# Startup schedule reworked across all five engines: batch 0 attention and batch 1 scores interleaved with the first threshold-search steps, with PSUM and load order changed to match

A Trainium2 kernel in raw Bass, reviewed for correctness before it was run.

## The reference

~~~python
import numpy as np
import jax
import jax.numpy as jnp
def _softmax(x, axis=-1):
    return jax.nn.softmax(x, axis=axis)
def _gelu(x):
    return jax.nn.gelu(x, approximate=True)
def _silu(x):
    return jax.nn.silu(x)
def _sigmoid(x):
    return jax.nn.sigmoid(x)
def _layernorm(x, axis=-1, eps=1e-05):
    m = jnp.mean(x, axis=axis, keepdims=True)
    v = jnp.var(x, axis=axis, keepdims=True)
    return (x - m) / jnp.sqrt(v + eps)
def _scatter_add(tgt, idx, src, axis=0):
    return tgt.at[idx].add(src)
def _segment_sum(src, seg, n):
    return jax.ops.segment_sum(src, seg, n)
kernel_name = 'mk_xattn_ffn_d1_seqx_r4_51acaf'
def setup_inputs(seed: int=0):
    np.random.seed(seed)
    _w = jnp.asarray
    def _rec_inputs():
        import jax
        import jax.numpy as jnp
        _rk = jax.random.key(seed)
        x = -0.0002928 + 1 * jax.random.normal(jax.random.fold_in(_rk, 1), (8, 512, 256), jnp.float32)
        _lenS = 512 - jax.random.randint(jax.random.fold_in(_rk, 7), (8,), 0, max(1, 512 // 4) + 1, jnp.int32)
        _lenS2 = 64 - jax.random.randint(jax.random.fold_in(_rk, 8), (8,), 0, max(1, 64 // 4) + 1, jnp.int32)
        _ctx_1024P = jax.random.normal(jax.random.fold_in(_rk, 11), (8, 16, 256), jnp.float32)
        _ctx_1024c = jax.random.dirichlet(jax.random.fold_in(_rk, 511), 0.3 * jnp.ones((16,), jnp.float32), (8, 64))
        _ctx_1024t = jnp.einsum('bsk,bkd->bsd', _ctx_1024c, _ctx_1024P)
        _ctx_1024t = _ctx_1024t * jax.lax.rsqrt(jnp.mean(jnp.square(_ctx_1024t)) + 1e-12) * 0.953939
        ctx_1024 = -1.39393e-06 + 0.999914 * (_ctx_1024t + 0.3 * jax.random.normal(jax.random.fold_in(_rk, 611), (8, 64, 256), jnp.float32))
        _validS = jnp.arange(512)[None, :] < _lenS[:, None]
        _validS2 = jnp.arange(64)[None, :] < _lenS2[:, None]
        _causal = jnp.tril(jnp.ones((512, 512), dtype=bool))
        mask_BxSxS2_ff1 = jnp.where(jnp.ones((8, 512, 64), dtype=bool), 1.0, 0.0).astype(jnp.float32)
        return (x, ctx_1024, mask_BxSxS2_ff1)
    x, ctx_1024, mask_BxSxS2_ff1 = _rec_inputs()
    def _L0_xattn_setup():
        import jax, jax.numpy as jnp
        import numpy as np
        B, S, D, H = (2, 512, 256, 16)
        DK = D // H
        key = jax.random.key(seed)
        ks = jax.random.split(key, 12)
        sc = 1.0 / np.sqrt(D)
        return {'target': jax.random.normal(ks[0], (B, S, D), jnp.float32), 'source': jax.random.normal(ks[1], (B, S, D), jnp.float32), 'memory': jax.random.normal(ks[2], (B, S, D), jnp.float32), 'mask': jnp.ones((B, S, S), jnp.float32), 'WQ': jax.random.normal(ks[3], (D, D), jnp.float32) * sc, 'bQ': jnp.zeros((D,), jnp.float32), 'WK': jax.random.normal(ks[4], (D, D), jnp.float32) * sc, 'bK': jnp.zeros((D,), jnp.float32), 'WV': jax.random.normal(ks[5], (D, D), jnp.float32) * sc, 'bV': jnp.zeros((D,), jnp.float32), 'Wp': jax.random.normal(ks[6], (D, D), jnp.float32) * sc, 'bp': jnp.zeros((D,), jnp.float32)}
    _L0_xattn_all = _L0_xattn_setup()
    _L0_xattn_in = {k: v for k, v in _L0_xattn_all.items() if k in ('WQ', 'bQ', 'WK', 'bK', 'WV', 'bV', 'Wp', 'bp')}
    del _L0_xattn_all
    def _L0_ffn_setup():
        import jax, jax.numpy as jnp
        import numpy as np
        NUM_EXPERTS = 8
        HIDDEN = 256
        D_FF = 1024
        SCALE = 0.8
        SPARSITY = 0.1
        def _perturb_attractive(w, scale=SCALE, sparsity=SPARSITY):
            a = jnp.abs(w)
            flat = a.ravel()
            n = flat.shape[0]
            k = max(1, int(n * sparsity / 2))
            s = jnp.sort(flat)
            thr_bot = s[k - 1]
            thr_top = s[n - k]
            tier = jnp.where(a >= thr_top, -1.0, jnp.where(a <= thr_bot, 1.0, 0.0))
            return w + scale * w * tier
        def _stack_expert_params(w):
            pw = _perturb_attractive(w)
            return jnp.concatenate([w[None], jnp.broadcast_to(pw, (NUM_EXPERTS - 1,) + w.shape)], axis=0)
        key = jax.random.key(seed)
        ks = jax.random.split(key, 6)
        B, S, H, F, E = (2, 512, HIDDEN, D_FF, NUM_EXPERTS)
        return {'x': jax.random.normal(ks[0], (B, S, H), dtype=jnp.float32), 'W1': jax.random.normal(ks[1], (H, F), dtype=jnp.float32) * (1.0 / np.sqrt(H)), 'b1': jax.random.normal(ks[2], (F,), dtype=jnp.float32) * 0.02, 'W2': jax.random.normal(ks[3], (F, H), dtype=jnp.float32) * (1.0 / np.sqrt(F)), 'b2': jax.random.normal(ks[4], (H,), dtype=jnp.float32) * 0.02, 'ln_gamma': jnp.ones((H,), dtype=jnp.float32), 'ln_beta': jnp.zeros((H,), dtype=jnp.float32), 'Wr': jax.random.normal(ks[5], (H, E), dtype=jnp.float32) * (1.0 / np.sqrt(H)), 'br': jnp.zeros((E,), dtype=jnp.float32)}
    _L0_ffn_all = _L0_ffn_setup()
    _L0_ffn_in = {k: v for k, v in _L0_ffn_all.items() if k in ('W1', 'b1', 'W2', 'b2', 'ln_gamma', 'ln_beta', 'Wr', 'br')}
    del _L0_ffn_all
    return {'x': x, 'ctx_1024': ctx_1024, 'mask_BxSxS2_ff1': mask_BxSxS2_ff1, 'L0_xattn_WQ': _L0_xattn_in['WQ'], 'L0_xattn_bQ': _L0_xattn_in['bQ'], 'L0_xattn_WK': _L0_xattn_in['WK'], 'L0_xattn_bK': _L0_xattn_in['bK'], 'L0_xattn_WV': _L0_xattn_in['WV'], 'L0_xattn_bV': _L0_xattn_in['bV'], 'L0_xattn_Wp': _L0_xattn_in['Wp'], 'L0_xattn_bp': _L0_xattn_in['bp'], 'L0_ffn_W1': _L0_ffn_in['W1'], 'L0_ffn_b1': _L0_ffn_in['b1'], 'L0_ffn_W2': _L0_ffn_in['W2'], 'L0_ffn_b2': _L0_ffn_in['b2'], 'L0_ffn_ln_gamma': _L0_ffn_in['ln_gamma'], 'L0_ffn_ln_beta': _L0_ffn_in['ln_beta'], 'L0_ffn_Wr': _L0_ffn_in['Wr'], 'L0_ffn_br': _L0_ffn_in['br']}
def reference(x, ctx_1024, mask_BxSxS2_ff1, L0_xattn_WQ, L0_xattn_bQ, L0_xattn_WK, L0_xattn_bK, L0_xattn_WV, L0_xattn_bV, L0_xattn_Wp, L0_xattn_bp, L0_ffn_W1, L0_ffn_b1, L0_ffn_W2, L0_ffn_b2, L0_ffn_ln_gamma, L0_ffn_ln_beta, L0_ffn_Wr, L0_ffn_br):
    import jax
    import jax.numpy as jnp
    def _L0_xattn_ref(target, source, memory, mask, WQ, bQ, WK, bK, WV, bV, Wp, bp):
        import jax, jax.numpy as jnp
        import numpy as np
        B, S, D, H = (2, 512, 256, 16)
        DK = D // H
        b = target.shape[0]
        Q = (target @ WQ + bQ).reshape(b, H, -1, DK)
        K = (source @ WK + bK).reshape(b, H, -1, DK)
        V = (memory @ WV + bV).reshape(b, H, -1, DK)
        scale = jnp.asarray(K.shape[-1], jnp.float32) ** 0.5
        QK_T = jnp.einsum('bhqd,bhkd->bhqk', Q, K)
        QK_T = QK_T * mask[:, None, :, :]
        attn = jax.nn.softmax(QK_T, axis=-1) / scale
        out = jnp.einsum('bhqk,bhkd->bhqd', attn, V)
        out = out.transpose(0, 2, 1, 3).reshape(b, -1, D)
        return out @ Wp + bp
    def _L0_ffn_ref(x, W1, b1, W2, b2, ln_gamma, ln_beta, Wr, br):
        import jax, jax.numpy as jnp
        import numpy as np
        NUM_EXPERTS = 8
        HIDDEN = 256
        D_FF = 1024
        SCALE = 0.8
        SPARSITY = 0.1
        def _perturb_attractive(w, scale=SCALE, sparsity=SPARSITY):
            a = jnp.abs(w)
            flat = a.ravel()
            n = flat.shape[0]
            k = max(1, int(n * sparsity / 2))
            s = jnp.sort(flat)
            thr_bot = s[k - 1]
            thr_top = s[n - k]
            tier = jnp.where(a >= thr_top, -1.0, jnp.where(a <= thr_bot, 1.0, 0.0))
            return w + scale * w * tier
        def _stack_expert_params(w):
            pw = _perturb_attractive(w)
            return jnp.concatenate([w[None], jnp.broadcast_to(pw, (NUM_EXPERTS - 1,) + w.shape)], axis=0)
        mu = jnp.mean(x, axis=-1, keepdims=True)
        var = jnp.mean(jnp.square(x - mu), axis=-1, keepdims=True)
        h = (x - mu) * jax.lax.rsqrt(var + 1e-05) * ln_gamma + ln_beta
        logits = jnp.einsum('bsh,he->bse', h, Wr) + br
        probs = jax.nn.softmax(logits, axis=-1)
        W1s = _stack_expert_params(W1)
        b1s = _stack_expert_params(b1)
        W2s = _stack_expert_params(W2)
        b2s = _stack_expert_params(b2)
        pre = jnp.einsum('bsh,ehf->besf', x, W1s) + b1s[None, :, None, :]
        act = jax.nn.gelu(pre)
        y = jnp.einsum('besf,efh->besh', act, W2s) + b2s[None, :, None, :]
        out = jnp.einsum('bse,besh->bsh', probs, y)
        return out
    x = x + _L0_xattn_ref(_layernorm(x, axis=-1), ctx_1024, ctx_1024, mask_BxSxS2_ff1, L0_xattn_WQ, L0_xattn_bQ, L0_xattn_WK, L0_xattn_bK, L0_xattn_WV, L0_xattn_bV, L0_xattn_Wp, L0_xattn_bp)
    x = x + _L0_ffn_ref(_layernorm(x, axis=-1), L0_ffn_W1, L0_ffn_b1, L0_ffn_W2, L0_ffn_b2, L0_ffn_ln_gamma, L0_ffn_ln_beta, L0_ffn_Wr, L0_ffn_br)
    return x
_drawn_inputs = setup_inputs
def setup_inputs(seed=0):
    import zlib
    import numpy as np
    out = dict(_drawn_inputs(seed))
    spreads = {'L0_xattn_bQ': (0.0, 0.1),
     'L0_xattn_bK': (0.0, 0.1),
     'L0_xattn_bV': (0.0, 0.442),
     'L0_xattn_bp': (0.0, 0.1),
     'L0_ffn_ln_gamma': (1.0, 0.6),
     'L0_ffn_ln_beta': (0.0, 0.8),
     'L0_ffn_br': (0.0, 0.8)}
    factors = {'L0_ffn_b1': 6.481, 'L0_ffn_b2': 3.768}
    for name, (base, spread) in spreads.items():
        noise = np.random.default_rng([zlib.crc32(name.encode()), seed]).standard_normal(out[name].shape)
        drawn = base * np.exp(spread * noise) if base else spread * noise
        out[name] = jnp.asarray(drawn.astype(out[name].dtype))
    for name, factor in factors.items():
        out[name] = (out[name] * factor).astype(out[name].dtype)
    return out
~~~

## The kernel before

This version passed the check below.

Parts that the change does not touch are left out, as marked.

~~~python
from contextlib import ExitStack
import concourse.bass as bass
from concourse import mybir
ALU = mybir.AluOpType
ACT = mybir.ActivationFunctionType
AX = mybir.AxisListType
F32 = mybir.dt.float32
F32R = mybir.dt.float32r
BF16 = mybir.dt.bfloat16
U16 = mybir.dt.uint16
U32 = mybir.dt.uint32
P = 128
EPS = 1e-5
SPARSITY = 0.1
SCALE = 0.8
BITS = (15, 16)
AHEAD = 3
class Signal:
    def __init__(self, handle, per):
        self.handle, self.per = handle, per
    def at(self, batch, count=None):
        return (batch + 1) * self.per + (self.per if count is None else count)
def build_program(nc, x, ctx_in, mask, WQ, bQ, WK, bK, WV, bV, Wp, bp,
                  W1, b1, W2, b2, gamma, beta, Wr, br, out):
    B, S, D = x.shape
    CT = ctx_in.shape[1]
    F = W1.shape[1]
    E = Wr.shape[1]
    H = 16
    DK = D // H
    NT = S // P
    DC = D // P
    FC = F // P
    HH = H // 2
    R = S // H
    C = S // R
    CC = C // NT
    G = H // 2
    VW = 2 * DK + 2
    KC = B * CT // P
    QG = 4
    HP = P // 2
# ... lines 43 to 46 left out
    SEARCH_N = [D * F, D * F, D * F, D * F, F, F, D, D]
    RANKS = [rank(n, s % 2 == 0) for s, n in enumerate(SEARCH_N)]
    NS = len(RANKS)
    WN = D * F // P
    ctx = ExitStack()
    def sb(name, shape, dt=F32):
        return ctx.enter_context(nc.sbuf_tensor(name, shape, dt))
    def sig(name, per=1):
        s = Signal(ctx.enter_context(nc.semaphore(name)), per)
        signals.append(s)
        return s
    def sem(name):
        return ctx.enter_context(nc.semaphore(name))
    signals = []
    key_of = [[0, 0, 1, 1], [0, 2, 1, 3]]
    ps_s, ps_l, ps_y, ps_m = (ctx.enter_context(nc.psum_tensor(f"ps_{n}", [P, 2, 512], F32)) for n in "slym")
    q_scr = nc.dram_tensor("q_scr", [2, B, H, DK, C, R], F32, kind="Internal").ap()
    v_scr = nc.dram_tensor("v_scr", [B, CT, D], F32, kind="Internal").ap()
    k_scr = nc.dram_tensor("k_scr", [B, CT, D], F32, kind="Internal").ap()
    kh_scr = nc.dram_tensor("kh_scr", [B, HP, 2 * QG * CT], F32, kind="Internal").ap()
    xt_scr = nc.dram_tensor("xt_scr", [B, P, DC * S], F32, kind="Internal").ap()
    acc_scr = nc.dram_tensor("acc_scr", [B, P, NT * (D + 1)], F32, kind="Internal").ap()
# ... lines 69 to 279 left out
    def after(b):
        return b + 1 if not isinstance(b, int) or b + 1 < B else b
    def three(eng, out_ap, a, b, first=True, last=True):
        eng.matmul(out_ap, a[0], b[0], start=first, stop=False)
        eng.matmul(out_ap, a[0], b[1], start=False, stop=False)
        return eng.matmul(out_ap, a[1], b[0], start=False, stop=last)
    def wait(eng, signal, batch, count=None):
        value = signal.at(batch, count)
        if not (isinstance(value, int) and value <= 0):
# ... lines 289 to 308 left out
    TURN = (BITS[0] - AHEAD) // 4
# ... lines 310 to 323 left out
    def _(sp):
# ... lines 325 to 332 left out
        def store_queries(b):
            for n, split in enumerate((q_hi, q_lo)):
                wait(sp, split, b)
                for m in range(DC):
                    sp.dma_start(q_scr[n, b].rearrange("h d c r -> (d c) h r")[m * P:(m + 1) * P],
                                 qn[n][:, m, :].rearrange("p (h r) -> p h r", r=R).bitcast(F32)).then_inc(q_out.handle, 16)
        def load_queries(b):
            wait(sp, q_out, b)
            wait(sp, s_product, b - 1)
            for n in range(2):
                sp.dma_start(qs[n * HP:(n + 1) * HP].bitcast(F32),
                             q_scr[n, b].rearrange("h d c r -> (h d) (c r)").rearrange("(m p) s -> p m s", p=HP)).then_inc(q_in.handle, 16)
        def load_context(b):
            wait(sp, s_product, b - 1)
            for n in range(2):
                for h in range(H // QG):
                    to = n * HP + DK * h
                    sp.dma_start(kbd[to:to + DK, :, :, h, :].rearrange("p n m k -> p (n m) k").bitcast(F32),
                                 kh_scr[b, DK * h:DK * h + DK].rearrange("p (n k) -> p n k", k=CT)).then_inc(k_in.handle, 16)
            wait(sp, s_masked, b - 1)
            load_mask(b)
            wait(sp, o_product, b - 1)
            for o in range(2):
                sp.dma_start(vbd[CT * o:CT * o + CT, :, DK * o:DK * o + DK],
                             v_scr[b].rearrange("t (c d) -> (t c) d", d=DK).rearrange("(g o k) d -> o k g d", k=CT, o=2)[o]).then_inc(v_in.handle, 16)
        def load_mask(b):
            for cc in range(CC):
                sp.dma_start(mk[cc * R:(cc + 1) * R], by_query(mask[b], cc)).then_inc(mask_in.handle, 16)
        def load_row(n, v):
            sp.dma_start(rows[:, n, :], v.rearrange("(a d) -> a d", a=1).to_broadcast([P, D])).then_inc(ld_row[n], 16)
        def store_keys(pair):
            sp.wait_ge(k_biased, 2 * pair + 2)
            sp.dma_start(k_scr.rearrange("b t d -> (b t) d").rearrange("(k p) d -> p k d", p=P)[:, 2 * pair:2 * pair + 2],
                         kvk[:, 2 * pair:2 * pair + 2]).then_inc(k_out[pair], 16)
        def load_turned_keys(pair, *batches):
            sp.wait_ge(k_out[pair], 16)
            for b in batches:
                sp.dma_start(kk[CT * (b % 2):CT * (b % 2) + CT, b // 2].rearrange("k (h d) -> k h d", d=DK),
                             k_scr[b].rearrange("t (c d) -> (t c) d", d=DK).rearrange("(h k) d -> k h d", k=CT)).then_inc(kk_in[pair], 16)
        with nc.allow_non_contiguous_dma(reason="small vectors laid out by partition"):
# ... lines 373 to 377 left out
            sp.dma_start(brow[0:FC], b1.rearrange("(c p) -> c p", p=P)).then_inc(ld_b, 16)
            sp.dma_start(brow[FC:FC + DC], b2.rearrange("(c p) -> c p", p=P)).then_inc(ld_b, 16)
            sp.dma_start(gam[:], gamma.rearrange("(c p) -> p c", p=P)).then_inc(ld_route, 16)
            sp.dma_start(bet[:], beta.rearrange("(c p) -> p c", p=P)).then_inc(ld_route, 16)
            sp.dma_start(wr[:], Wr.rearrange("(c p) e -> p c e", p=P)).then_inc(ld_route, 16)
            sp.dma_start(brb[:], br.rearrange("(a e) -> a e", a=1).to_broadcast([P, E])).then_inc(ld_route, 16)
        store_keys(0)
        load_x(1)
# ... lines 386 to 389 left out
        for m in range(DC):
            wait(sp, q_lo, 0, m + 1)
            sp.dma_start(q_scr[1, 0].rearrange("h d c r -> (d c) h r")[m * P:(m + 1) * P],
                         qn[1][:, m, :].rearrange("p (h r) -> p h r", r=R).bitcast(F32)).then_inc(q_out.handle, 16)
        sp.wait_ge(k_lo, 1)
        for half_rows in range(2):
            sp.dma_start(kh_scr[0].rearrange("p (n a o k) -> n o p a k", n=2, a=2, o=2)[1, half_rows],
                         kT[1][HP * half_rows:HP * half_rows + HP, :, 0:CT].bitcast(F32)).then_inc(kh_first, 16)
        sp.wait_ge(kh_first, 64)
        sp.wait_ge(eye_ready, 5)
        for h in range(H // QG):
            sp.dma_start(kbd[DK * h:DK * h + DK, :, :, h, :].rearrange("p n m k -> p (n m) k").bitcast(F32),
                         kh_scr[0, DK * h:DK * h + DK].rearrange("p (n k) -> p n k", k=CT)).then_inc(k_in.handle, 16)
        load_queries(0)
        sp.wait_ge(v_biased, KC)
        sp.dma_start(v_scr.rearrange("b t d -> (b t) d").rearrange("(k p) d -> p k d", p=P), kvv[:]).then_inc(v_out, 16)
        store_keys(1)
        load_x(2)
        sp.wait_ge(v_out, 16)
        for o in range(2):
            sp.dma_start(vbd[CT * o:CT * o + CT, :, DK * o:DK * o + DK],
                         v_scr[0].rearrange("t (c d) -> (t c) d", d=DK).rearrange("(g o k) d -> o k g d", k=CT, o=2)[o]).then_inc(v_in.handle, 16)
        load_turned_keys(1, 4, 5, 6, 7)
        store_queries(1)
        load_row(2, bp)
        load_residual(0)
        sp.dma_start(b2row[:, 0, :], b2.rearrange("(a d) -> a d", a=1).to_broadcast([P, D])).then_inc(ld_b2row, 16)
        load_queries(1)
        sp.wait_ge(kh_out, 16 * 8)
        load_context(1)
        sp.wait_ge(k_lo, 2)
        for n in range(2):
            for m in range(QG):
                half_rows = slice(HP * (m % 2), HP * (m % 2) + HP)
                sp.dma_start(kh_scr.rearrange("b p (n m k) -> n m p b k", n=2, m=QG)[n, m][:, 4:B],
                             kT[n][half_rows, m // 2, 4 * CT:].rearrange("p (b k) -> p b k", k=CT).bitcast(F32)).then_inc(kh_out, 16)
        wait(sp, x2T_ready, 0)
        sp.dma_start(xt_scr[0], x2T.rearrange("p c s -> p (c s)")).then_inc(x2T_out.handle, 16)
        sp.wait_ge(w_lo, 8)
        sp.wait_ge(key_lower, 2)
        wait(sp, x2_ready, 0)
        sp.dma_start(keep[:], x2[:]).then_inc(keep_in.handle, 16)
        sp.wait_ge(kh_out, 16 * 16)
        def put_expert(b):
            wait(sp, ex[0]["mixed"], b)
            sp.dma_start(acc_scr[b], acc[:].rearrange("p t d -> p (t d)")).then_inc(ex[0]["acc_io"].handle, 16)
        def body(i, rnd, last=False, turn=False):
            if not isinstance(i, int) or i + 2 < B:
                load_x(i + 2)
            load_residual(i)
# ... lines 440 to 488 left out
    def _(pe):
        def w_of(n, c, cols):
            return [w[:, n, c, cols] for w in wqp]
        def turn_queries_input(b, free=None):
# ... lines 493 to 497 left out
            mm.then_inc(xT_turned.handle, 1)
        def queries(b, to=ps_s, only=None):
            wait(pe, xT_hi, b)
            wait(pe, xT_lo, b)
            if to is ps_s:
                wait(pe, pT_ready, b - 1, 2)
            for m in (range(DC) if only is None else only):
# ... lines 505 to 507 left out
                mm.then_inc(q_product.handle, 1)
        def scores(b, j, m, first=False):
            if j == 0:
                wait(pe, q_in, b)
# ... lines 512 to 524 left out
            mm.then_inc(s_product.handle, 1)
        def turn_probs(b, j, last=False, to=ps_s):
            wait(pe, p_exp, b, j + 1)
            if j == 0 and to is ps_y:
# ... lines 529 to 538 left out
                wait(pe, pT_ready, b, j)
            for n in range(G):
                mm = pe.transpose(to[:, n // 4, (n % 4) * P:(n % 4 + 1) * P], sc[:, j, n * P:(n + 1) * P], ident[:])
            mm.then_inc(p_turned.handle, 1)
        def values(b, j):
            wait(pe, pT_ready, b, j + 1)
            if j == 0:
                wait(pe, v_in, b)
                wait(pe, r_step, b - 1, 2)
            else:
                wait(pe, o_norm, b, j)
            for n in range(G):
                mm = pe.matmul(ps_m[:, 0, n * VW:(n + 1) * VW], pT[:, j % 2, n * P:(n + 1) * P], vbd[:, n, :],
                               start=True, stop=True)
            mm.then_inc(o_product.handle, 1)
        def turn_output(b, to=ps_s):
            wait(pe, o_norm, b)
            wait(pe, pT_ready, b)
            if to is ps_l:
                pe.wait_ge(k_lo, 2)
            for c in range(DC):
                for t in range(NT):
                    mm = pe.transpose(to[:, c, t * P:(t + 1) * P], on[:, t, c * P:(c + 1) * P], ident[:])
            mm.then_inc(o_turned.handle, 1)
        def project(b, n, to=ps_s):
            if n == 0:
                wait(pe, oT_hi, b)
                wait(pe, oT_lo, b)
            for t in (2 * n, 2 * n + 1):
                for c in range(DC):
                    mm = three(pe, to[:, t // 2, (t % 2) * D:(t % 2) * D + D],
                               [o[:, c, t * P:(t + 1) * P] for o in oT], w_of(1, c, slice(0, D)), c == 0, c == DC - 1)
            mm.then_inc(a_product.handle, 1)
        def turn_x2(b, to=ps_s):
            wait(pe, ln[1]["xhat"], b)
            wait(pe, x2_ready, b)
            if to is ps_s and (not isinstance(b, int) or b + 1 < B):
                wait(pe, s_masked, b + 1, 4)
            for c in range(DC):
                for t in range(NT):
                    mm = pe.transpose(to[:, c, t * P:(t + 1) * P], xh[1][:, t, c * P:(c + 1) * P], ident[:])
            mm.then_inc(x2_turned.handle, 1)
        def router(b, t):
            if t == 0:
                wait(pe, x2T_ready, b)
# ... lines 584 to 608 left out
        def output(e, b, f):
# ... lines 610 to 618 left out
            mm.then_inc(s["y_step"].handle, 1)
        def count(k, s):
            wait(pe, below_step, k - 1)
            wait(pe, ind_ready, k, s + 1)
# ... lines 623 to 625 left out
            mm.then_inc(ind_counted.handle, 1)
        def total(k):
            wait(pe, cnt_ready, k)
            pe.matmul(ps_m[:, 1, NS:2 * NS], ones[:], cnt[:], start=True, stop=True).then_inc(total_ready.handle, 1)
        def project_context(n, pair, to, signal):
            for k in (2 * pair, 2 * pair + 1):
                for c in range(DC):
# ... lines 633 to 635 left out
            mm.then_inc(signal, 1)
        def turn_pair(pair, to, src):
            for k in (2 * pair, 2 * pair + 1):
                for c in range(DC):
# ... lines 640 to 645 left out
        pe.wait_ge(ctx_lo, 1)
        pe.wait_ge(proj_lo[1], 1)
        project_context(0, 0, ps_l, k_product)
        turn_queries_input(0)
        pe.wait_ge(ld_b, 32)
        pe.transpose(ps_y[:, 0, 0:FC + DC], brow[:], ident[0:FC + DC, 0:FC + DC]).then_inc(b_turned, 1)
        pe.wait_ge(proj_lo[0], 1)
        queries(0)
        pe.wait_ge(route_w, 2 * DC)
# ... lines 655 to 657 left out
        pe.wait_ge(kk_in[0], 64)
        turn_pair(0, ps_l, kk).then_inc(k_turned, 1)
        pe.wait_ge(proj_lo[2], 1)
        pe.wait_ge(b_ready, 1)
        for pair in range(2):
            project_context(1, pair, ps_y, v_product)
        project_context(0, 1, ps_l, k_product)
        turn_queries_input(1, (q_lo, 0))
        pe.wait_ge(consts_ready, 5)
        for s in range(2):
            count(0, s)
        wait(pe, xT_lo, 1)
        scores(0, 0, 0)
        scores(0, 0, 1)
        pe.wait_ge(k_biased, KC)
        queries(1, ps_l, (0,))
        scores(0, 1, 0)
        scores(0, 1, 1)
        total(0)
        queries(1, ps_l, (1,))
        turn_probs(0, 0, to=ps_y)
        scores(0, 2, 0)
        scores(0, 2, 1)
        pe.wait_ge(route_ready, 1)
        values(0, 0)
        scores(0, 3, 0)
        scores(0, 3, 1)
        turn_probs(0, 1, to=ps_y)
        values(0, 1)
        for s in range(2):
            count(1, s)
        turn_probs(0, 2, to=ps_y)
        total(1)
        values(0, 2)
        turn_probs(0, 3, to=ps_y)
        pe.wait_ge(kk_in[1], 64)
        wait(pe, q_lo, 1)
        turn_pair(1, ps_l, kk).then_inc(k_turned, 1)
        values(0, 3)
        for s in range(2):
            count(2, s)
        pe.wait_ge(proj_lo[3], 1)
        turn_output(0, ps_l)
        total(2)
        scores(1, 0, 0, True)
        scores(1, 0, 1, True)
        project(0, 0, ps_l)
        project(0, 1, ps_l)
        for s in range(2):
            count(3, s)
        scores(1, 1, 0, True)
        scores(1, 1, 1, True)
        total(3)
        for s in range(2):
            count(4, s)
        turn_x2(0, ps_l)
        scores(1, 2, 0, True)
        scores(1, 2, 1, True)
        total(4)
        for t in range(NT):
            router(0, t)
        scores(1, 3, 0, True)
        scores(1, 3, 1, True)
        for s in range(2):
            count(5, s)
        total(5)
        for s in range(2):
            count(6, s)
        def body(i, rnd, last=False, turn=False):
            k = step_of(i, rnd)
            def h(f):
                if f == 0:
                    pe.wait_ge(w_lo, 8)
                hidden(0, i - 1, f)
            def o(f):
                output(0, i - 1, f)
            def c(n, *which):
                if (n or not turn) and not (n and last):
                    for s in which:
                        count(k + n, s)
            def t(n):
                if (n or not turn) and not (n and last):
                    total(k + n)
            def r(*which):
                for n in which:
                    router(i, n)
# ... lines 744 to 821 left out
    def _(act):
# ... lines 823 to 826 left out
        def high_queries(b):
            wait(act, q_out, b - 1)
            for m in range(DC):
                wait(act, q_product, b, m + 1)
                act.activation(qn[0][:, m, :], ps_s[:, m, :], ACT.Identity, bias=bq[:, m:m + 1]).then_inc(q_hi.handle, 1)
        def probs(b, j):
            wait(act, s_shifted, b, j + 1)
            act.activation(sc[:, j, :], sc[:, j, :], ACT.Exp).then_inc(p_exp.handle, 1)
        def sum_signs(k, rnd, which=(2, 3)):
            wait(act, cand_step, k - 1)
            for s in which:
                act.activation(ind[s][:], key[:, key_of[rnd][s], :], ACT.Sign, bias=cand[:, s:s + 1], scale=-1.0,
                               accum_out=signs[:, s - 2:s - 1]).then_inc(signs_summed.handle, 1)
        def turned(b, j, src=ps_s):
            wait(act, p_turned, b, j + 1)
            wait(act, o_product, b if j >= 2 else b - 1, j - 1 if j >= 2 else j + 3)
            act.activation(pT[:, j % 2, :], src[:].rearrange("p a b -> p (a b)"), ACT.Copy).then_inc(pT_ready.handle, 1)
        def high_output(b, src=ps_s):
            wait(act, o_turned, b)
            wait(act, a_product, b - 1)
# ... lines 847 to 881 left out
        def normalise(b, n=0, dst=xa, src=xa):
            s = ln[n]
            wait(act, s["shift"], b)
            for t in range(NT):
                act.activation(dst[:, t, :], src[:, t, :], ACT.Identity, bias=shiftby[n][:, t:t + 1],
                               scale=rstd[n][:, t:t + 1]).then_inc(s["xhat"].handle, 1)
        def store_split_keys(n, *parts):
            for m in parts:
                half_rows = slice(HP * (m % 2), HP * (m % 2) + HP)
                act.dma_start(kh_scr.rearrange("b p (n m k) -> n m p b k", n=2, m=QG)[n, m][:, 1:4],
                              kT[n][half_rows, m // 2, CT:4 * CT].rearrange("p (b k) -> p b k", k=CT).bitcast(F32)).then_inc(kh_out, 16)
        def lower_halves(n):
            low_half = wraw[:, n, :].bitcast(U16).rearrange("p (n two) -> p n two", two=2)[:, :, 0]
            act.activation(key[:, 2 + n, :], low_half, ACT.Copy).then_inc(key_lower, 1)
# ... lines 896 to 904 left out
        for n, w, row in ((1, WK, bK), (2, WV, bV)):
            act.dma_start(view(region_a, n * DC * D, DC, D), w.rearrange("(c p) n -> p c n", p=P)).then_inc(ld_w4[n], 16)
            act.dma_start(rows[:, n - 1, :], row.rearrange("(a d) -> a d", a=1).to_broadcast([P, D])).then_inc(ld_row[n - 1], 16)
        high_pair(0, cT[0], ps_m, ctx_turned, ctx_hi)
        high_projection(1, wkv[0][:, 0])
# ... lines 910 to 923 left out
        high_pair(0, kT[0], ps_l, k_turned, k_hi)
        act.wait_ge(k_hi, 1)
        for half_rows in range(2):
            act.dma_start(kh_scr[0].rearrange("p (n a o k) -> n o p a k", n=2, a=2, o=2)[0, half_rows],
                          kT[0][HP * half_rows:HP * half_rows + HP, :, 0:CT].bitcast(F32)).then_inc(kh_first, 16)
        normalise(1)
        act.wait_ge(kh_first, 64)
        act.wait_ge(eye_ready, 5)
        for h in range(H // QG):
            act.dma_start(kbd[HP + DK * h:HP + DK * h + DK, :, :, h, :].rearrange("p n m k -> p (n m) k").bitcast(F32),
                          kh_scr[0, DK * h:DK * h + DK].rearrange("p (n k) -> p n k", k=CT)).then_inc(k_in.handle, 16)
        high_queries_input(1)
        act.wait_ge(ld_w[1], 16)
        act.activation(w2s[0][:], wraw[:, 1, :], ACT.Copy).then_inc(w_hi, 1)
        high_projection(3, wqp[0][:, 1])
        act.wait_ge(state_ready, NS + 5)
        act.wait_ge(key_ready, 6)
        sum_signs(0, 0)
        first_queries(1, 0, ps_l)
        act.wait_ge(k_lo, 1)
        probs(0, 0)
        first_queries(1, 1, ps_l)
        store_split_keys(0, 0, 1)
        act.wait_ge(v_out, 16)
        turned(0, 0, ps_y)
        probs(0, 1)
        store_split_keys(0, 2, 3)
        sum_signs(1, 0)
        probs(0, 2)
        turned(0, 1, ps_y)
        store_split_keys(1, 0, 1)
        probs(0, 3)
        turned(0, 2, ps_y)
        store_split_keys(1, 2, 3)
        sum_signs(2, 0)
        turned(0, 3, ps_y)
        high_pair(1, kT[0], ps_l, k_turned, k_hi)
        high_output(0, ps_l)
        sum_signs(3, 0)
        for n in range(2):
            lower_halves(n)
        sum_signs(4, 0)
        normalise(0, 1, xh[1], x2)
        act.wait_ge(w_lo, 8)
        copy_x2(0, ps_l)
        high_x2(0)
        probs(1, 0)
        sum_signs(5, 0)
        probs(1, 1)
        act.wait_ge(kh_out, 16 * 16)
        sum_signs(6, 0)
        def body(i, rnd, last=False, turn=False):
            def more_gelu(f):
                gelu(0, i - 1, f)
            k = step_of(i, rnd)
            def cmp(n, *which):
                if (n or not turn) and not (n and last):
                    sum_signs(k + n, rnd, which)
            probs(i, 2)
            turned(i, 0)
            more_gelu(0)
            if not last:
                high_queries_input(i + 1)
            more_gelu(1)
            cmp(0, 2)
            turned(i, 1)
            more_gelu(2)
            cmp(0, 3)
# ... lines 992 to 1009 left out
            if last:
                wait(act, ln[1]["shift"], i)
                for t in range(NT):
                    act.activation(xh[1][:, t, :], x2[:, t, :], ACT.Identity, bias=shiftby[1][:, t:t + 1],
# ... lines 1014 to 1046 left out
    def _(pool):
# ... lines 1048 to 1062 left out
        pool.memset(kbd[:].rearrange("p n m h k -> p (n m h k)").bitcast(F32), 0.0).then_inc(eye_ready, 1)
        def rsqrt(n, b):
            s = ln[n]
            wait(pool, s["var"], b)
            pool.tensor_tensor(rstd[n][:], var[n][:], mhalf[:], ALU.pow).then_inc(s["rstd"].handle, 1)
            wait(pool, s["rstd"], b)
            pool.tensor_tensor(shiftby[n][:], nmean[n][:], rstd[n][:], ALU.mult).then_inc(s["shift"].handle, 1)
        def normalise(n, b, src, *tiles):
            s = ln[n]
            if 0 in tiles:
                wait(pool, s["shift"], b)
                wait(pool, xT_turned if n == 0 else x2_turned, b - 1)
                pool.tensor_tensor(tick[:], mhalf[:, 0:1], mhalf[:, 0:1], ALU.add)
            for t in tiles:
                pool.tensor_scalar(xh[n][:, t, :], src[:, t, :], rstd[n][:, t:t + 1], shiftby[n][:, t:t + 1],
                                   ALU.mult, ALU.add).then_inc(s["xhat"].handle, 1)
        def shift(b, j):
            wait(pool, s_max, b, j + 1)
            m = sc[:, j, :].rearrange("p (h k) -> p h k", k=CT)
            pool.tensor_tensor(m, m, mx[:, j, :].unsqueeze(2).to_broadcast([P, H, CT]), ALU.subtract).then_inc(s_shifted.handle, 1)
        def router_rsqrt(b):
            wait(pool, r_step, b - 1, 1)
# ... lines 1085 to 1098 left out
            s = ex[e]
            wait(pool, s["g_hi"], b, f + 1)
            wait(pool, s["y_step"], b if f >= 4 else b - 1, f - 3 if f >= 4 else f + 5)
            pool.tensor_tensor(gs[1][:, f % 4, :], g[:, f % 4, :], gs[0][:, f % 4, :].bitcast(F32), ALU.subtract).then_inc(s["g_lo"].handle, 1)
        def low_weights(n, ws, *pieces):
            pool.wait_ge(w_hi, n + 1)
            for f in pieces:
                cols = slice(f * (WN // 4), (f + 1) * (WN // 4))
                pool.tensor_tensor(ws[1][:, cols], wraw[:, n, cols], ws[0][:, cols].bitcast(F32), ALU.subtract).then_inc(w_lo, 1)
        rsqrt(0, 0)
        low_weights(0, w1s, 0, 1)
        rsqrt(0, 1)
        low_weights(0, w1s, 2, 3)
        low_weights(1, w2s, 0, 1, 2, 3)
        shift(0, 0)
        shift(0, 1)
        shift(0, 2)
        shift(0, 3)
        rsqrt(0, 2)
        pool.wait_ge(ld_row[2], 16)
        for t in range(NT):
            bias_residual(0, t)
        normalise(0, 2, xa, 0, 1, 2, 3)
        rsqrt(1, 0)
        router_rsqrt(0)
        shift(1, 0)
        shift(1, 1)
        def body(i, rnd, last=False, turn=False):
            more = not isinstance(i, int) or i + 2 < B
            def low(f):
                low_part(0, i - 1, f)
            shift(i, 2)
            shift(i, 3)
            low(0)
            if more:
                rsqrt(0, i + 2)
            low(1)
            if more:
                normalise(0, i + 2, xa, 0, 1)
            bias_residual(i, 0)
            bias_residual(i, 1)
            bias_residual(i, 2)
            low(2)
            if more:
# ... lines 1143 to 1160 left out
    def _(dve):
# ... lines 1162 to 1179 left out
        def low_queries(b, src=ps_s, blocks=range(DC)):
            for m in blocks:
                wait(dve, q_hi, b, m + 1)
                dve.scalar_tensor_tensor(qn[1][:, m, :], src[:, m, :], bq[:, m:m + 1], qn[0][:, m, :].bitcast(F32),
                                         ALU.add, ALU.subtract).then_inc(q_lo.handle, 1)
        def low_x2(b):
            wait(dve, ex[0]["x2_hi"], b)
            dve.tensor_tensor(x2s[1][:], x2T, x2s[0][:].bitcast(F32), ALU.subtract).then_inc(ex[0]["x2_lo"].handle, 1)
        def mask_scores(b, j, n):
            m = sc[:, j, :].rearrange("p (h k) -> p h k", k=CT)
            if j == 0 and n == 0:
# ... lines 1191 to 1193 left out
            dve.tensor_tensor(m[:, n * HH:(n + 1) * HH], ps_s[:, n, :].rearrange("p (h k) -> p h k", k=CT),
                              mk[:, j, :].unsqueeze(1).to_broadcast([P, HH, CT]), ALU.mult).then_inc(s_masked.handle, 1)
        def top_scores(b, j):
            wait(dve, s_masked, b, DC * (j + 1))
            dve.tensor_reduce(mx[:, j, :], sc[:, j, :].rearrange("p (h k) -> p h k", k=CT), AX.X, ALU.max).then_inc(s_max.handle, 1)
        def normalise_output(b, j):
# ... lines 1200 to 1210 left out
            i.then_inc(o_norm.handle, 1)
        def low_output(b, src=ps_s):
            wait(dve, oT_hi, b)
            dve.tensor_tensor(oT[1], src[:], oT[0].bitcast(F32), ALU.subtract).then_inc(oT_lo.handle, 1)
# ... lines 1215 to 1225 left out
        def over(ap):
            return ap.unsqueeze(2).to_broadcast([P, NT, E])
        def logits(b):
            wait(dve, r_product, b)
            wait(dve, r_rstd, b)
            dve.tensor_tensor(lgr, ps_m[:, 0, 0:NT * E].rearrange("p (t e) -> p t e", e=E), over(rrstd[:]), ALU.mult).then_inc(r_step.handle, 1)
            wait(dve, r_step, b, 1)
            dve.tensor_tensor(lg[:], lgr, rc[:].unsqueeze(1).to_broadcast([P, NT, E]), ALU.add).then_inc(r_step.handle, 1)
            wait(dve, r_step, b, 2)
            dve.tensor_reduce(lmx[:], lg[:], AX.X, ALU.max).then_inc(r_step.handle, 1)
# ... lines 1236 to 1247 left out
        def base(e, b):
# ... lines 1249 to 1256 left out
            for t in range(NT):
                weight = p0[:, t:t + 1] if e == 0 else acc[:, t, D:D + 1]
                onto = keep[:, t, :] if e == 0 else acc[:, t, 0:D]
                dve.scalar_tensor_tensor(onto, b2row[:, e, :], weight, onto, ALU.mult, ALU.add).then_inc(s["based"].handle, 1)
        def mix(e, b):
            s = ex[e]
# ... lines 1263 to 1277 left out
        def compare_small(k):
            dve.tensor_tensor(sind[:], skey[:], cand[:, 4:NS].unsqueeze(2).to_broadcast([P, 4, FC]), ALU.is_le).then_inc(sind_ready.handle, 1)
        def compares(k, rnd):
            for s in range(2):
                compare(k, rnd, s)
            compare_small(k)
        def counts(k):
            wait(dve, total_ready, k - 1)
            wait(dve, sind_ready, k)
# ... lines 1287 to 1290 left out
            dve.tensor_scalar(cnt[:, 2:4], signs[:], 0.5, float(WN // 2), ALU.mult, ALU.add).then_inc(cnt_ready.handle, 1)
        def decide(k):
            wait(dve, total_ready, k)
            totals = ps_m[:, 1, NS:2 * NS]
# ... lines 1295 to 1343 left out
        def low_projection(n, hi, lo):
# ... lines 1345 to 1349 left out
            for c in range(DC):
                i = dve.tensor_tensor(lo[:, c], src[:, c], hi[:, c].bitcast(F32), ALU.subtract)
            i.then_inc(proj_lo[n], 1)
        def low_pair(pair, dst, src, hi_signal, signal):
            dve.wait_ge(hi_signal, pair + 1)
            hi, lo = (t[:, :, 2 * pair * P:2 * pair * P + 2 * P].rearrange("p c (k t) -> p k c t", t=P) for t in dst)
# ... lines 1356 to 1373 left out
        dve.wait_ge(b_turned, 1)
        dve.tensor_copy(bias[:, 0, :], ps_y[:, 0, 0:FC + DC]).then_inc(b_ready, 1)
        low_projection(2, wkv[0][:, 1], wkv[1][:, 1])
        keys_of(0)
# ... lines 1378 to 1396 left out
        for pair in range(2):
            bias_context(pair, kvv, ps_y, bvb, v_product, v_biased)
        bias_context(1, kvk, ps_l, bkb, k_product, k_biased)
        keys_of(1)
        dve.wait_ge(state_ready, NS + 5)
        dve.wait_ge(key_ready, 6)
        compares(0, 0)
        low_queries_input(1)
        low_projection(3, wqp[0][:, 1], wqp[1][:, 1])
        mask_scores(0, 0, 0)
        mask_scores(0, 0, 1)
        top_scores(0, 0)
        counts(0)
        mask_scores(0, 1, 0)
        mask_scores(0, 1, 1)
        top_scores(0, 1)
        decide(0)
        low_queries(1, ps_l)
        mask_scores(0, 2, 0)
        mask_scores(0, 2, 1)
        top_scores(0, 2)
        dve.wait_ge(k_out[0], 16)
        dve.wait_ge(k_out[1], 16)
        normalise_output(0, 0)
        mask_scores(0, 3, 0)
        mask_scores(0, 3, 1)
        top_scores(0, 3)
        compares(1, 0)
        normalise_output(0, 1)
        counts(1)
        decide(1)
        compares(2, 0)
        normalise_output(0, 2)
        wait(dve, x_in, 2)
        stats(0, 2, xa)
        low_pair(1, kT, ps_l, k_hi, k_lo)
        counts(2)
        normalise_output(0, 3)
        decide(2)
        compares(3, 0)
        low_output(0, ps_l)
        mask_scores(1, 0, 0)
        mask_scores(1, 0, 1)
        counts(3)
        top_scores(1, 0)
        decide(3)
        add_residual(0, ps_l)
        stats(1, 0, x2)
        compares(4, 0)
        mask_scores(1, 1, 0)
        mask_scores(1, 1, 1)
        top_scores(1, 1)
        counts(4)
        decide(4)
        compares(5, 0)
        mask_scores(1, 2, 0)
        mask_scores(1, 2, 1)
        low_x2(0)
        top_scores(1, 2)
        logits(0)
        counts(5)
        mask_scores(1, 3, 0)
        mask_scores(1, 3, 1)
        decide(5)
        compares(6, 0)
        counts(6)
        steps = [0]
        def done_then(ins):
            steps[0] += 1
            ins.then_inc(tier_step, 1)
            dve.wait_ge(tier_step, steps[0])
        def mark_tiers(w, m, tr, s):
            limit = thr[:].rearrange("p s two -> p (s two)").bitcast(F32)
            done_then(dve.tensor_scalar(m.bitcast(U32), w.bitcast(U32), 0x7FFFFFFF, None, ALU.bitwise_and))
            done_then(dve.tensor_scalar(tr, m, limit[:, s:s + 1], -2.0, ALU.is_ge, ALU.mult))
            done_then(dve.scalar_tensor_tensor(tr, m, limit[:, s + 1:s + 2], tr, ALU.is_le, ALU.add))
        def apply_tiers(dst, w, tr, done):
            done_then(dve.tensor_scalar(tr, tr, -1.0, SCALE, ALU.max, ALU.mult))
            dve.scalar_tensor_tensor(dst, tr, 1.0, w, ALU.add, ALU.mult).then_inc(done, 1)
        def mark_weights(n, h):
            if h == 0:
                dve.wait_ge(ld_again[n], 32)
            mark_tiers(wagain[n][h], mag[:, h * F:(h + 1) * F], tier[:, h * F:(h + 1) * F], 2 * n)
        def perturb_weights(n, h):
# ... lines 1481 to 1484 left out
        def perturb_output_bias():
            dve.wait_ge(ld_b2row, 16)
            mark_tiers(b2row[:, 0, :], mag[:, 0:D], tier[:, F:F + D], 6)
            apply_tiers(b2row[:, 1, :], b2row[:, 0, :], tier[:, F:F + D], pb_ready)
# ... lines 1489 to 1505 left out
        def body(i, rnd, last=False, turn=False):
# ... lines 1507 to 1516 left out
            def dec(n):
                if (n or not turn) and not (n and last):
                    decide(k + n)
            def mask_one(j, n, top=True):
                if not last:
                    mask_scores(i + 1, j, n)
# ... lines 1523 to 1628 left out
_INS = ["x", "ctx_1024", "mask_BxSxS2_ff1", "L0_xattn_WQ", "L0_xattn_bQ", "L0_xattn_WK", "L0_xattn_bK",
        "L0_xattn_WV", "L0_xattn_bV", "L0_xattn_Wp", "L0_xattn_bp", "L0_ffn_W1", "L0_ffn_b1", "L0_ffn_W2",
        "L0_ffn_b2", "L0_ffn_ln_gamma", "L0_ffn_ln_beta", "L0_ffn_Wr", "L0_ffn_br"]
def kernel(**inputs):
# ... lines 1633 to 1637 left out
    for name in _INS:
        a = np.ascontiguousarray(inputs[name])
        arrays["in_" + name] = a
        args.append(nc.dram_tensor("in_" + name, a.shape, mybir.dt.from_np(a.dtype), kind="ExternalInput").ap())
    args.append(nc.dram_tensor("out_x", inputs["x"].shape, F32, kind="ExternalOutput").ap())
# ... lines 1643 to 1645 left out
~~~

## The change

The change shortens the straight-line prologue before the batch loop. Search steps are spread more evenly among the attention work of batches 0 and 1, and the output transpose of batch 0 moves from `ps_l` to `ps_y` so that it need not wait for `k_lo >= 2`, the split of the second key pair. The batch 1 query, key and mask loads are issued ahead of less urgent ones, with the value load split into `load_values`. The loop bodies are unchanged.

~~~diff
--- before.py
+++ after.py
@@ -350,8 +350,11 @@
                     sp.dma_start(kbd[to:to + DK, :, :, h, :].rearrange("p n m k -> p (n m) k").bitcast(F32),
                                  kh_scr[b, DK * h:DK * h + DK].rearrange("p (n k) -> p n k", k=CT)).then_inc(k_in.handle, 16)
             wait(sp, s_masked, b - 1)
             load_mask(b)
+            if not (isinstance(b, int) and b == 1):
+                load_values(b)
+        def load_values(b):
             wait(sp, o_product, b - 1)
             for o in range(2):
                 sp.dma_start(vbd[CT * o:CT * o + CT, :, DK * o:DK * o + DK],
                              v_scr[b].rearrange("t (c d) -> (t c) d", d=DK).rearrange("(g o k) d -> o k g d", k=CT, o=2)[o]).then_inc(v_in.handle, 16)
@@ -410,14 +413,15 @@
             sp.dma_start(vbd[CT * o:CT * o + CT, :, DK * o:DK * o + DK],
                          v_scr[0].rearrange("t (c d) -> (t c) d", d=DK).rearrange("(g o k) d -> o k g d", k=CT, o=2)[o]).then_inc(v_in.handle, 16)
         load_turned_keys(1, 4, 5, 6, 7)
         store_queries(1)
+        load_queries(1)
         load_row(2, bp)
         load_residual(0)
-        sp.dma_start(b2row[:, 0, :], b2.rearrange("(a d) -> a d", a=1).to_broadcast([P, D])).then_inc(ld_b2row, 16)
-        load_queries(1)
         sp.wait_ge(kh_out, 16 * 8)
         load_context(1)
+        sp.dma_start(b2row[:, 0, :], b2.rearrange("(a d) -> a d", a=1).to_broadcast([P, D])).then_inc(ld_b2row, 16)
+        load_values(1)
         sp.wait_ge(k_lo, 2)
         for n in range(2):
             for m in range(QG):
                 half_rows = slice(HP * (m % 2), HP * (m % 2) + HP)
@@ -553,16 +557,16 @@
             mm.then_inc(o_product.handle, 1)
         def turn_output(b, to=ps_s):
             wait(pe, o_norm, b)
             wait(pe, pT_ready, b)
-            if to is ps_l:
-                pe.wait_ge(k_lo, 2)
             for c in range(DC):
                 for t in range(NT):
                     mm = pe.transpose(to[:, c, t * P:(t + 1) * P], on[:, t, c * P:(c + 1) * P], ident[:])
             mm.then_inc(o_turned.handle, 1)
         def project(b, n, to=ps_s):
             if n == 0:
+                if to is ps_l:
+                    pe.wait_ge(k_lo, 2)
                 wait(pe, oT_hi, b)
                 wait(pe, oT_lo, b)
             for t in (2 * n, 2 * n + 1):
                 for c in range(DC):
@@ -679,51 +683,49 @@
         scores(0, 2, 0)
         scores(0, 2, 1)
         pe.wait_ge(route_ready, 1)
         values(0, 0)
+        turn_probs(0, 1, to=ps_y)
         scores(0, 3, 0)
         scores(0, 3, 1)
-        turn_probs(0, 1, to=ps_y)
-        values(0, 1)
         for s in range(2):
             count(1, s)
+        values(0, 1)
         turn_probs(0, 2, to=ps_y)
         total(1)
         values(0, 2)
         turn_probs(0, 3, to=ps_y)
+        for s in range(2):
+            count(2, s)
+        values(0, 3)
         pe.wait_ge(kk_in[1], 64)
         wait(pe, q_lo, 1)
         turn_pair(1, ps_l, kk).then_inc(k_turned, 1)
-        values(0, 3)
+        total(2)
+        turn_output(0, ps_y)
         for s in range(2):
-            count(2, s)
-        pe.wait_ge(proj_lo[3], 1)
-        turn_output(0, ps_l)
-        total(2)
+            count(3, s)
         scores(1, 0, 0, True)
         scores(1, 0, 1, True)
+        total(3)
+        pe.wait_ge(proj_lo[3], 1)
         project(0, 0, ps_l)
         project(0, 1, ps_l)
         for s in range(2):
-            count(3, s)
+            count(4, s)
         scores(1, 1, 0, True)
         scores(1, 1, 1, True)
-        total(3)
-        for s in range(2):
-            count(4, s)
-        turn_x2(0, ps_l)
         scores(1, 2, 0, True)
         scores(1, 2, 1, True)
         total(4)
+        turn_x2(0, ps_l)
+        for s in range(2):
+            count(5, s)
+        scores(1, 3, 0, True)
+        scores(1, 3, 1, True)
+        total(5)
         for t in range(NT):
             router(0, t)
-        scores(1, 3, 0, True)
-        scores(1, 3, 1, True)
-        for s in range(2):
-            count(5, s)
-        total(5)
-        for s in range(2):
-            count(6, s)
         def body(i, rnd, last=False, turn=False):
             k = step_of(i, rnd)
             def h(f):
                 if f == 0:
@@ -947,29 +949,29 @@
         act.wait_ge(v_out, 16)
         turned(0, 0, ps_y)
         probs(0, 1)
         store_split_keys(0, 2, 3)
-        sum_signs(1, 0)
-        probs(0, 2)
         turned(0, 1, ps_y)
         store_split_keys(1, 0, 1)
-        probs(0, 3)
+        probs(0, 2)
+        sum_signs(1, 0)
         turned(0, 2, ps_y)
         store_split_keys(1, 2, 3)
+        probs(0, 3)
+        turned(0, 3, ps_y)
         sum_signs(2, 0)
-        turned(0, 3, ps_y)
         high_pair(1, kT[0], ps_l, k_turned, k_hi)
-        high_output(0, ps_l)
+        high_output(0, ps_y)
         sum_signs(3, 0)
-        for n in range(2):
-            lower_halves(n)
+        lower_halves(0)
         sum_signs(4, 0)
+        lower_halves(1)
         normalise(0, 1, xh[1], x2)
+        sum_signs(5, 0)
         act.wait_ge(w_lo, 8)
         copy_x2(0, ps_l)
         high_x2(0)
         probs(1, 0)
-        sum_signs(5, 0)
         probs(1, 1)
         act.wait_ge(kh_out, 16 * 16)
         sum_signs(6, 0)
         def body(i, rnd, last=False, turn=False):
@@ -1113,16 +1115,16 @@
         shift(0, 0)
         shift(0, 1)
         shift(0, 2)
         shift(0, 3)
-        rsqrt(0, 2)
         pool.wait_ge(ld_row[2], 16)
         for t in range(NT):
             bias_residual(0, t)
+        rsqrt(0, 2)
         normalise(0, 2, xa, 0, 1, 2, 3)
+        shift(1, 0)
         rsqrt(1, 0)
         router_rsqrt(0)
-        shift(1, 0)
         shift(1, 1)
         def body(i, rnd, last=False, turn=False):
             more = not isinstance(i, int) or i + 2 < B
             def low(f):
@@ -1411,8 +1413,9 @@
         mask_scores(0, 1, 1)
         top_scores(0, 1)
         decide(0)
         low_queries(1, ps_l)
+        compares(1, 0)
         mask_scores(0, 2, 0)
         mask_scores(0, 2, 1)
         top_scores(0, 2)
         dve.wait_ge(k_out[0], 16)
@@ -1420,47 +1423,45 @@
         normalise_output(0, 0)
         mask_scores(0, 3, 0)
         mask_scores(0, 3, 1)
         top_scores(0, 3)
-        compares(1, 0)
+        counts(1)
         normalise_output(0, 1)
-        counts(1)
         decide(1)
         compares(2, 0)
         normalise_output(0, 2)
         wait(dve, x_in, 2)
         stats(0, 2, xa)
-        low_pair(1, kT, ps_l, k_hi, k_lo)
         counts(2)
         normalise_output(0, 3)
         decide(2)
         compares(3, 0)
-        low_output(0, ps_l)
+        low_pair(1, kT, ps_l, k_hi, k_lo)
+        low_output(0, ps_y)
+        counts(3)
         mask_scores(1, 0, 0)
         mask_scores(1, 0, 1)
-        counts(3)
+        decide(3)
+        compares(4, 0)
         top_scores(1, 0)
-        decide(3)
         add_residual(0, ps_l)
         stats(1, 0, x2)
-        compares(4, 0)
+        counts(4)
         mask_scores(1, 1, 0)
         mask_scores(1, 1, 1)
         top_scores(1, 1)
-        counts(4)
+        mask_scores(1, 2, 0)
+        mask_scores(1, 2, 1)
         decide(4)
         compares(5, 0)
-        mask_scores(1, 2, 0)
-        mask_scores(1, 2, 1)
-        low_x2(0)
         top_scores(1, 2)
-        logits(0)
         counts(5)
         mask_scores(1, 3, 0)
         mask_scores(1, 3, 1)
+        low_x2(0)
         decide(5)
         compares(6, 0)
-        counts(6)
+        logits(0)
         steps = [0]
         def done_then(ins):
             steps[0] += 1
             ins.then_inc(tier_step, 1)
~~~

## The check

The check is the build for the chip, then a run in the instruction-level simulator with its race detector on. The run must end, and the outputs must be finite and agree with the reference within bounds. The ways it can end:

A. it passes
B. a data race: two accesses to the same memory (SBUF, PSUM or DRAM) that nothing orders, a PSUM bank conflict among them
C. a semaphore race: a wait that different increments can meet, or an increment or clear that is not ordered with a wait and can change what the wait sees
D. deadlock or hang: instructions wait on each other for ever, whether the build finds the cycle, the simulator stops, or the run times out
E. NaN or inf turns up in an output or on the way
F. wrong values: finite, but they differ from the reference by more than the check allows
G. a read of memory that was never written or still holds another tile's data, or an access out of bounds
H. the build refuses the kernel: no space, an operand or instruction that the hardware rules do not allow, or a check of the builder such as low-precision accumulation
I. the chip stops the program with an error

## The review, before the run

All ordering is by hand-written semaphores, so each moved call was traced on its own engine and against its partners.

**PSUM `ps_y` (safe).** `turn_output(0, ps_y)` reuses the banks of `turn_probs(0, j, to=ps_y)`. It still has `wait(pe, pT_ready, b)`, so all four ScalarE copies out of `ps_y` are done. `high_output` and `low_output` both read `ps_y` now. The later `project(0, 0, ps_l)` waits for `oT_hi` and `oT_lo`, so later PE writes to `ps_y` follow these reads.

**PSUM `ps_l` (safe).** `turn_pair(1, ps_l, kk)` still waits for `q_lo` of batch 1. The `k_lo >= 2` wait moved into `project`, now the first writer of `ps_l` after the keys. `turn_x2(0, ps_l)` waits for `x2_ready`, hence for `add_residual`.

**PSUM `ps_m` (safe).** Values and router use bank 0; counts and totals use bank 1. `router(0, t)` comes after the last `values(0, 3)` has been normalised.

**SP loads (safe).**
- `load_queries(1)` now blocks on `s_product` of batch 0 ahead of `load_row(2, bp)`. Nothing leading to `scores(0, 3)` needs `bp`, because the pool engine waits for `ld_row[2]` only after `shift(0, 3)`.
- `load_context(1)` skips the values and `load_values(1)` follows explicitly. Later batches still load them inside `load_context`.
- `kh_out` reaches 128 from the eight `store_split_keys` DMAs.

**Prologue order, steps 0 to 5 (no cycle found).**
- Step 1: `compares(1, 0)` precedes PE `count(1, s)`. `sum_signs(1, 0)` follows `probs(0, 2)`, which needs the pool engine's `shift(0, 2)` and, through it, `top_scores(0, 2)`. `counts(1)` and `total(1)` follow.
- Step 4: `total(4)` sits behind `scores(1, 2)`, which needs `mask_scores(1, 1)`. DVE issues that before `decide(4)`.
- Step 5: `sum_signs(5, 0)` follows `normalise(0, 1, ...)`, and PE `count(5, s)` follows `turn_x2`. DVE has already issued `stats(1, 0, x2)`, which releases the pool's `rsqrt(1, 0)`.
- Pool: `shift(1, 0)` ahead of `rsqrt(1, 0)` needs `top_scores(1, 0)`, which DVE issues before `add_residual`.

**Step 6 (least trusted).** A search step needs `compares`, `sum_signs`, two `count` calls, `counts`, `total` and `decide`. The earlier prologue ended with compares, sign sums, counts and PE counts all through step 6, and with totals and decisions through step 5. The loop therefore had only `total(6)` and `decide(6)` left to supply.

The new version keeps `compares(6, 0)` on DVE and `sum_signs(6, 0)` on ScalarE. It drops both `count(6, s)` calls on PE and `counts(6)` on DVE. No hunk adds them elsewhere, and the hunk offsets show that both bodies are untouched.

ScalarE's body starts with `cmp(0, 2)`, that is `sum_signs(k, ...)`. Its prologue already did step 6, so `k` should be 7 at `i = 1`. `AHEAD = 3` plus four steps per batch and `TURN = 3` give the same number. PE's `c(0, ...)` is then `count(7, s)`. The body cannot also have issued `count(6, s)`: the old version would have double-incremented `ind_counted`, and every later wait on it would have passed a step early.

In numbers, `ind_counted` receives 12 PE increments from the prologue instead of 14. `cnt_ready` stops at its step 5 level. `total(6)` begins with `wait(pe, cnt_ready, k)`, one step above that level. `decide(6)` begins with `wait(dve, total_ready, k)`. DVE cannot reach `counts(7)` before `decide(6)`, so nothing else can raise `cnt_ready`. ScalarE's `sum_signs(7)` then waits for `cand_step` of step 6, and the remaining engines drain behind them.

The residual doubt is that the full bodies are not shown. A hidden call for step 6 would rescue this version, but it would have broken the earlier one.

**Numerics, shapes, uninitialised reads.** No operand, dtype or slice changes except the PSUM tensor that the output transpose writes and that `high_output` and `low_output` read, and `ps_y` has the same `[P, 2, 512]` shape.

Chances: A 0.10, B 0.06, C 0.04, D 0.74, E 0.01, F 0.03, G 0.01, H 0.01, I 0.00.

Forecast: D

## The result

The version deadlocked.

~~~text
DeadlockException: Deadlock detected!
simulate(): machine quiescent with 11 timeline(s) still parked — deadlock:
  core 0 I-1412: parked on DeviceAcquire { device: Engine { engine: PE, component: WAIT_STAGE }, role: OTHER, parts: DeviceParts { mask: 65535, mode: 0 } }
  core 0 I-1412: parked on SemWait { wait: SyncWait { sync_type: semaphore, id: 164, ant_name: Some("cnt_ready"), wait_mode: sem_ge_reg, wait_value: None, wait_reg: Some("PE_tmp_1409") }, receive_overhead_ns: 29 }
  core 0 I-5612: parked on SemWait { wait: SyncWait { sync_type: semaphore, id: 199, ant_name: Some("s_max"), wait_mode: sem_ge_reg, wait_value: None, wait_reg: Some("Pool_tmp_5609") }, receive_overhead_ns: 35 }
  core 0 I-6483: parked on SemWait { wait: SyncWait { sync_type: semaphore, id: 165, ant_name: Some("total_ready"), wait_mode: sem_ge_reg, wait_value: None, wait_reg: Some("DVE_tmp_6480") }, receive_overhead_ns: 7 }
  core 0 I-6486: parked on DeviceAcquire { device: Engine { engine: DVE, component: WAIT_STAGE }, role: OTHER, parts: DeviceParts { mask: 65535, mode: 0 } }
  core 0 I-8061: parked on SemWait { wait: SyncWait { sync_type: semaphore, id: 191, ant_name: Some("xT_turned"), wait_mode: sem_ge_reg, wait_value: None, wait_reg: Some("SP_tmp_278") }, receive_overhead_ns: 0 }
  core 0 I-8126: parked on DeviceAcquire { device: Engine { engine: PE, component: WAIT_STAGE }, role: OTHER, parts: DeviceParts { mask: 65535, mode: 0 } }
  core 0 I-8171: parked on SemWait { wait: SyncWait { sync_type: semaphore, id: 191, ant_name: Some("xT_turned"), wait_mode: sem_ge_reg, wait_value: None, wait_reg: Some("Activation_tmp_4772") }, receive_overhead_ns: 4 }
  core 0 I-8191: parked on DeviceAcquire { device: Engine { engine: Pool, component: WAIT_STAGE }, role: OTHER, parts: DeviceParts { mask: 65535, mode: 0 } }
  Core 0: PE waits for DVE, DVE waits for PE.
  The program has branches, so an instruction said to be still to come may never run.
  Core 0: PE is stuck at I-1412 (Matmult, kernel.py:633): cnt_ready (Sem164) is 21 and must be >= 24. DVE I-6558 (TensorReduce, kernel.py:1289) would add 1, but comes 36 instructions after I-6483, where DVE is stuck; 47 more instructions would add to it.
  Core 0: DVE is stuck at I-6483 (TensorTensor, kernel.py:1297): total_ready (Sem165) is 7 and must be >= 8. PE I-1412 (Matmult, kernel.py:633) would add 1, but PE is stuck at it; 16 more instructions would add to it.
[cut]
~~~

## The repair

A later version passed the same check. Against the failing version:

~~~diff
--- before.py
+++ after.py
@@ -719,18 +719,20 @@
         total(4)
         turn_x2(0, ps_l)
         for s in range(2):
             count(5, s)
         scores(1, 3, 0, True)
         scores(1, 3, 1, True)
         total(5)
         for t in range(NT):
             router(0, t)
+        for s in range(2):
+            count(6, s)
         def body(i, rnd, last=False, turn=False):
             k = step_of(i, rnd)
             def h(f):
                 if f == 0:
                     pe.wait_ge(w_lo, 8)
                 hidden(0, i - 1, f)
             def o(f):
                 output(0, i - 1, f)
             def c(n, *which):
@@ -1453,20 +1455,21 @@
         mask_scores(1, 2, 1)
         decide(4)
         compares(5, 0)
         top_scores(1, 2)
         counts(5)
         mask_scores(1, 3, 0)
         mask_scores(1, 3, 1)
         low_x2(0)
         decide(5)
+        logits(0)
         compares(6, 0)
-        logits(0)
+        counts(6)
         steps = [0]
         def done_then(ins):
             steps[0] += 1
             ins.then_inc(tier_step, 1)
             dve.wait_ge(tier_step, steps[0])
         def mark_tiers(w, m, tr, s):
             limit = thr[:].rearrange("p s two -> p (s two)").bitcast(F32)
             done_then(dve.tensor_scalar(m.bitcast(U32), w.bitcast(U32), 0x7FFFFFFF, None, ALU.bitwise_and))
             done_then(dve.tensor_scalar(tr, m, limit[:, s:s + 1], -2.0, ALU.is_ge, ALU.mult))
~~~

## Which parts matter

Each of these was run through the same check:

- only the part of the repair at lines 728 to 728 (from `def body(i, rnd, last=False, turn=False):`) of the failing version: deadlocked, as before
- only the part of the repair at lines 1462 to 1463 (from `compares(6, 0)`) of the failing version: deadlocked, as before

## Why

The fault is an omission. The change deletes the tail of search step 6 from two engines' straight-line code and leaves the loop bodies as they were. On PE the removed lines are `for s in range(2):` / `count(6, s)`, just before `def body`. On DVE the removed line is `counts(6)`, where the diff ends the prologue with `logits(0)` instead. The front of step 6 stays: `compares(6, 0)` on DVE and `sum_signs(6, 0)` on ScalarE.

**Arithmetic.** `Signal.at` gives `(batch + 1) * self.per + self.per` when no count is passed.
- With the default `per` of 1, step 6 of `total_ready` is 7 + 1 = 8, and step 5 is 7. The tool reports "total_ready (Sem165) is 7 and must be >= 8", so the stuck wait is `decide(6)`.
- For `cnt_ready`, 21 and 24 fit `per` = 3: step 5 is 18 + 3 = 21 and step 6 is 21 + 3 = 24. The stuck wait is `total(6)`. The declaration of `cnt_ready` is left out, so 3 is inferred from these numbers.

On these two semaphores all increments of steps 0 to 5 had arrived, and none of step 6.

**Order of events.**
1. DVE runs its prologue through `decide(5)`, `compares(6, 0)` and `logits(0)`, then enters the loop. It reaches I-6483, the first instruction of `decide(6)`, which waits for PE's `total(6)`.
2. The next DVE instruction that adds to `cnt_ready` is I-6558, inside `counts`, 36 instructions after I-6483. It belongs to a later step.
3. PE reaches I-1412, the matmul of `total(6)`, and waits for `cnt_ready` at 24. That matmul is the next instruction in PE's order that would raise `total_ready`, to 8.

So PE's `total(6)` waits for an increment that, in DVE's code order, lies behind `decide(6)`. `decide(6)` waits for PE's `total(6)`. In the earlier version `counts(6)` stood ahead of `decide(6)` and raised `cnt_ready` for the step.

The other parked waits are followers. SP and ScalarE wait on `xT_turned`, which PE's `turn_queries_input` raises. Pool waits on `s_max`, which DVE's `top_scores` raises.

**The repair.** It restores `count(6, s)` on PE after the router, and `counts(6)` on DVE after `compares(6, 0)`. Together they pass.
- PE part alone still deadlocked. With no `counts(6)`, nothing ahead of `decide(6)` on DVE brings `cnt_ready` from 21 to 24.
- DVE part alone still deadlocked. The likely reason is that `counts(6)` waits for PE's counts through `ind_counted`, but those lines are left out and the message of that run is not printed.

So both parts are needed, and the repair cures the fault. It supplies the missing work of the step and does not merely lower a wait.

The repair also moves `logits(0)` ahead of `compares(6, 0)`. That move was only run together with `counts(6)`. On the lines shown neither order makes a cycle: PE's `router(0, t)` comes before `count(6, s)` and does not depend on `compares(6, 0)`. A version with `counts(6)` added and `logits(0)` left in place: not run.

The moves to `ps_y`, the `k_lo` wait, `load_values` and the other interleavings, `logits(0)` apart, stay as they are in the passing version, so they did not cause this by themselves.

## On a chip

The kernel would very probably hang on a chip too: PE and DVE each wait for a semaphore value that only the other can bring about, behind its own wait. This rests on the code and on the Trainium skill's "Debugging Trainium Hangs", which lists unsatisfiable semaphore waits as a cause of kernel hangs. A chip run is not shown.

## The review in hindsight

The review was right, with the right cause and the right letter. The deciding step was to list what one search step needs (`compares`, `sum_signs`, two `count` calls, `counts`, `total`, `decide`) and tick step 6 off engine by engine. It found that the diff "drops both `count(6, s)` calls on PE and `counts(6)` on DVE" and that no other hunk adds them.

It then closed the loophole that the unseen bodies might supply them: ScalarE's prologue already does step 6 before its body's `cmp(0, 2)`, and a second `count(6, s)` would have broken the earlier version. Its statements that `cnt_ready` stops at the step 5 level and that DVE cannot reach `counts(7)` before `decide(6)` match the tool's 21 against 24 and the 36 instructions after I-6483.

One small flaw is real. The review said ScalarE stops because "`sum_signs(7)` then waits for `cand_step` of step 6". The tool shows ScalarE parked on `xT_turned`. The review also said that ScalarE's body starts with `cmp(0, 2)`, but the printed body puts `probs(i, 2)`, `high_queries_input(i + 1)` and other calls ahead of it. The stop is probably in `high_queries_input`, whose lines are left out. It does not affect the verdict.

## What to carry to other kernels

When a prologue is reordered by hand, make a table of step against engine and tick every producer and consumer call that the loop expects to find done. A step left half finished by calls deleted on two engines looks like one more move in a long diff. Count each semaphore's increments up to the loop's first wait: here 21 stood where 24 was needed. If a step's work spans engines, restoring it on one engine alone may not be enough; here neither part was.
